# Run most of the common expert two token tiles at a time over four PSUM banks, move the rank counts to another bank, re-cut the arena, and unroll the final scatter-add

A Trainium2 kernel in raw Bass, reviewed for correctness before it was run.

## The reference

~~~python
import numpy as np
import jax
import jax.numpy as jnp
def _softmax(x, axis=-1):
    return jax.nn.softmax(x, axis=axis)
def _gelu(x):
    return jax.nn.gelu(x, approximate=True)
def _silu(x):
    return jax.nn.silu(x)
def _sigmoid(x):
    return jax.nn.sigmoid(x)
def _layernorm(x, axis=-1, eps=1e-05):
    m = jnp.mean(x, axis=axis, keepdims=True)
    v = jnp.var(x, axis=axis, keepdims=True)
    return (x - m) / jnp.sqrt(v + eps)
def _scatter_add(tgt, idx, src, axis=0):
    return tgt.at[idx].add(src)
def _segment_sum(src, seg, n):
    return jax.ops.segment_sum(src, seg, n)
kernel_name = 'mk_vit_tower_d1_tok_img768_r4_48a25b'
def setup_inputs(seed: int=0):
    np.random.seed(seed)
    _w = jnp.asarray
    def _rec_inputs():
        import jax
        import jax.numpy as jnp
        _rk = jax.random.key(seed)
        x = -0.000222058 + 0.999998 * jax.random.normal(jax.random.fold_in(_rk, 1), (64, 3, 96, 96), jnp.float32)
        return x
    x = _rec_inputs()
    def _L0_tok_setup():
        import jax, jax.numpy as jnp
        import numpy as np
        from jax import lax
        HIDDEN = 192
        C_IN = 3
        PATCH = 16
        SIDE = 32
        NUM_PATCHES = SIDE * SIDE
        def _position_ids(nb_h, nb_w):
            boundaries = np.arange(1.0 / SIDE, 1.0, 1.0 / SIDE, dtype=np.float32)
            frac_h = np.arange(0.0, 1.0 - 1e-06, 1.0 / nb_h, dtype=np.float32)
            frac_w = np.arange(0.0, 1.0 - 1e-06, 1.0 / nb_w, dtype=np.float32)
            bh = np.searchsorted(boundaries, frac_h, side='right')
            bw = np.searchsorted(boundaries, frac_w, side='right')
            return jnp.asarray((bh[:, None] * SIDE + bw).reshape(-1), dtype=jnp.int32)
        key = jax.random.key(seed)
        k1, k2, k3 = jax.random.split(key, 3)
        pixel_values = jax.random.normal(k1, (32, C_IN, 128, 128), dtype=jnp.float32)
        conv_w = jax.random.normal(k2, (HIDDEN, C_IN, PATCH, PATCH), dtype=jnp.float32) * 0.02
        conv_b = jnp.zeros((HIDDEN,), dtype=jnp.float32)
        pos_table = jax.random.normal(k3, (NUM_PATCHES, HIDDEN), dtype=jnp.float32) * 0.02
        return {'pixel_values': pixel_values, 'conv_w': conv_w, 'conv_b': conv_b, 'pos_table': pos_table}
    _L0_tok_all = _L0_tok_setup()
    _L0_tok_in = {k: v for k, v in _L0_tok_all.items() if k in ('conv_w', 'conv_b', 'pos_table')}
    del _L0_tok_all
    def _L0_attn_setup():
        import jax, jax.numpy as jnp
        import numpy as np
        NHEAD = 12
        EPS = 1e-05
        def layernorm_nobias(x, gamma):
            mu = jnp.mean(x, axis=-1, keepdims=True)
            var = jnp.var(x, axis=-1, keepdims=True)
            return (x - mu) * jax.lax.rsqrt(var + EPS) * gamma
        key = jax.random.key(seed)
        ks = jax.random.split(key, 10)
        b, l, d = (4, 512, 192)
        s = d ** (-0.5)
        return {'x': jax.random.normal(ks[0], (b, l, d), jnp.float32), 'Wq': jax.random.normal(ks[1], (d, d), jnp.float32) * s, 'Wk': jax.random.normal(ks[2], (d, d), jnp.float32) * s, 'bk': jax.random.normal(ks[3], (d,), jnp.float32) * 0.02, 'Wv': jax.random.normal(ks[4], (d, d), jnp.float32) * s, 'bv': jax.random.normal(ks[5], (d,), jnp.float32) * 0.02, 'gq': jnp.ones((d,), jnp.float32), 'gk': jnp.ones((d,), jnp.float32), 'Wo': jax.random.normal(ks[6], (d, d), jnp.float32) * s, 'bo': jnp.zeros((d,), jnp.float32)}
    _L0_attn_all = _L0_attn_setup()
    _L0_attn_in = {k: v for k, v in _L0_attn_all.items() if k in ('Wq', 'Wk', 'bk', 'Wv', 'bv', 'gq', 'gk', 'Wo', 'bo')}
    del _L0_attn_all
    def _L0_ffn_setup():
        import jax, jax.numpy as jnp
        import numpy as np
        D_MODEL = 192
        D_FF = 768
        N_EXPERTS = 9
        key = jax.random.key(seed)
        ks = jax.random.split(key, 7)
        scale = 0.02
        return {'x': jax.random.normal(ks[0], (2, 256, D_MODEL), jnp.float32), 'Ws': jax.random.normal(ks[1], (D_MODEL, N_EXPERTS), jnp.float32) * scale, 'bs': jnp.zeros((N_EXPERTS,), jnp.float32), 'W1': jax.random.normal(ks[2], (N_EXPERTS, D_MODEL, D_FF), jnp.float32) * scale, 'b1': jnp.zeros((N_EXPERTS, D_FF), jnp.float32), 'W2': jax.random.normal(ks[3], (N_EXPERTS, D_FF, D_MODEL), jnp.float32) * scale, 'b2': jnp.zeros((N_EXPERTS, D_MODEL), jnp.float32)}
    _L0_ffn_all = _L0_ffn_setup()
    _L0_ffn_in = {k: v for k, v in _L0_ffn_all.items() if k in ('Ws', 'bs', 'W1', 'b1', 'W2', 'b2')}
    del _L0_ffn_all
    return {'x': x, 'L0_tok_conv_w': _L0_tok_in['conv_w'], 'L0_tok_conv_b': _L0_tok_in['conv_b'], 'L0_tok_pos_table': _L0_tok_in['pos_table'], 'L0_attn_Wq': _L0_attn_in['Wq'], 'L0_attn_Wk': _L0_attn_in['Wk'], 'L0_attn_bk': _L0_attn_in['bk'], 'L0_attn_Wv': _L0_attn_in['Wv'], 'L0_attn_bv': _L0_attn_in['bv'], 'L0_attn_gq': _L0_attn_in['gq'], 'L0_attn_gk': _L0_attn_in['gk'], 'L0_attn_Wo': _L0_attn_in['Wo'], 'L0_attn_bo': _L0_attn_in['bo'], 'L0_ffn_Ws': _L0_ffn_in['Ws'], 'L0_ffn_bs': _L0_ffn_in['bs'], 'L0_ffn_W1': _L0_ffn_in['W1'], 'L0_ffn_b1': _L0_ffn_in['b1'], 'L0_ffn_W2': _L0_ffn_in['W2'], 'L0_ffn_b2': _L0_ffn_in['b2']}
def reference(x, L0_tok_conv_w, L0_tok_conv_b, L0_tok_pos_table, L0_attn_Wq, L0_attn_Wk, L0_attn_bk, L0_attn_Wv, L0_attn_bv, L0_attn_gq, L0_attn_gk, L0_attn_Wo, L0_attn_bo, L0_ffn_Ws, L0_ffn_bs, L0_ffn_W1, L0_ffn_b1, L0_ffn_W2, L0_ffn_b2):
    import jax
    import jax.numpy as jnp
    def _L0_tok_ref(pixel_values, conv_w, conv_b, pos_table):
        import jax, jax.numpy as jnp
        import numpy as np
        from jax import lax
        HIDDEN = 192
        C_IN = 3
        PATCH = 16
        SIDE = 32
        NUM_PATCHES = SIDE * SIDE
        def _position_ids(nb_h, nb_w):
            boundaries = np.arange(1.0 / SIDE, 1.0, 1.0 / SIDE, dtype=np.float32)
            frac_h = np.arange(0.0, 1.0 - 1e-06, 1.0 / nb_h, dtype=np.float32)
            frac_w = np.arange(0.0, 1.0 - 1e-06, 1.0 / nb_w, dtype=np.float32)
            bh = np.searchsorted(boundaries, frac_h, side='right')
            bw = np.searchsorted(boundaries, frac_w, side='right')
            return jnp.asarray((bh[:, None] * SIDE + bw).reshape(-1), dtype=jnp.int32)
        B, _, H, W = pixel_values.shape
        nb_h, nb_w = (H // PATCH, W // PATCH)
        patches = lax.conv_general_dilated(pixel_values, conv_w, window_strides=(PATCH, PATCH), padding='VALID', dimension_numbers=('NCHW', 'OIHW', 'NCHW'))
        patches = patches + conv_b[None, :, None, None]
        embeddings = patches.reshape(B, HIDDEN, nb_h * nb_w).transpose(0, 2, 1)
        pos_ids = _position_ids(nb_h, nb_w)
        pos_emb = pos_table[pos_ids]
        return embeddings + pos_emb[None, :, :]
    def _L0_attn_ref(x, Wq, Wk, bk, Wv, bv, gq, gk, Wo, bo):
        import jax, jax.numpy as jnp
        import numpy as np
        NHEAD = 12
        EPS = 1e-05
        def layernorm_nobias(x, gamma):
            mu = jnp.mean(x, axis=-1, keepdims=True)
            var = jnp.var(x, axis=-1, keepdims=True)
            return (x - mu) * jax.lax.rsqrt(var + EPS) * gamma
        b, l, d = x.shape
        n = NHEAD
        hd = d // n
        scale = hd ** (-0.5)
        q = layernorm_nobias(x @ Wq.T, gq)
        k = layernorm_nobias(x @ Wk.T + bk, gk)
        v = x @ Wv.T + bv
        q = q.reshape(b, l, n, hd).transpose(0, 2, 1, 3)
        k = k.reshape(b, l, n, hd).transpose(0, 2, 1, 3)
        v = v.reshape(b, l, n, hd).transpose(0, 2, 1, 3)
        scores = jnp.einsum('bnqd,bnkd->bnqk', q, k) * scale
        attn = jax.nn.softmax(scores, axis=-2)
        o = jnp.einsum('bnqk,bnkd->bnqd', attn, v)
        o = o.transpose(0, 2, 1, 3).reshape(b, l, d)
        return o @ Wo.T + bo + x
    def _L0_ffn_ref(x, Ws, bs, W1, b1, W2, b2):
        import jax, jax.numpy as jnp
        import numpy as np
        D_MODEL = 192
        D_FF = 768
        N_EXPERTS = 9
        B, S, d = x.shape
        xt = x.reshape(-1, d)
        route_prob = jax.nn.softmax(xt @ Ws + bs, axis=-1)
        p = jnp.max(route_prob, axis=-1)
        routes = jnp.argmax(route_prob, axis=-1)
        h = jax.nn.gelu(jnp.einsum('td,edf->tef', xt, W1) + b1, approximate=False)
        out = jnp.einsum('tef,efd->ted', h, W2) + b2
        common = out[:, 0, :]
        sel = jnp.take_along_axis(out, routes[:, None, None], axis=1)[:, 0, :]
        scaling = (p / jax.lax.stop_gradient(p))[:, None]
        pe = p[:, None]
        final = jnp.where((routes == 0)[:, None], common * scaling, pe * sel + (1.0 - pe) * common)
        return final.reshape(B, S, d)
    h = _L0_tok_ref(x, L0_tok_conv_w, L0_tok_conv_b, L0_tok_pos_table)
    h = h + _L0_attn_ref(_layernorm(h, axis=-1), L0_attn_Wq, L0_attn_Wk, L0_attn_bk, L0_attn_Wv, L0_attn_bv, L0_attn_gq, L0_attn_gk, L0_attn_Wo, L0_attn_bo)
    h = h + _L0_ffn_ref(_layernorm(h, axis=-1), L0_ffn_Ws, L0_ffn_bs, L0_ffn_W1, L0_ffn_b1, L0_ffn_W2, L0_ffn_b2)
    return h
_drawn_inputs = setup_inputs
def setup_inputs(seed=0):
    import zlib
    import numpy as np
    out = dict(_drawn_inputs(seed))
    spreads = {'L0_tok_conv_b': (0.0, 0.1),
     'L0_attn_gq': (1.0, 0.554),
     'L0_attn_gk': (1.0, 0.2),
     'L0_attn_bo': (0.0, 0.1),
     'L0_ffn_bs': (0.0, 0.8),
     'L0_ffn_b1': (0.0, 0.503),
     'L0_ffn_b2': (0.0, 0.1)}
    factors = {'L0_attn_bk': 8.0, 'L0_attn_bv': 3.746, 'L0_ffn_Ws': 4.257}
    for name, (base, spread) in spreads.items():
        noise = np.random.default_rng([zlib.crc32(name.encode()), seed]).standard_normal(out[name].shape)
        drawn = base * np.exp(spread * noise) if base else spread * noise
        out[name] = jnp.asarray(drawn.astype(out[name].dtype))
    for name, factor in factors.items():
        out[name] = (out[name] * factor).astype(out[name].dtype)
    return out
~~~

## The kernel before

This version passed the check below.

Parts that the change does not touch are left out, as marked.

~~~python
from contextlib import ExitStack
import concourse.bass as bass
from concourse import mybir
F32 = mybir.dt.float32
I32 = mybir.dt.int32
ALU = mybir.AluOpType
ACT = mybir.ActivationFunctionType
AX = mybir.AxisListType
P = 128
IMAGES, CHANNELS, SIDE = 64, 3, 96
PATCH = 16
GRID = SIDE // PATCH
SEQ = GRID * GRID
TOKENS = IMAGES * SEQ
TILES = TOKENS // P
D = 192
DB = D - P
PIXELS = CHANNELS * PATCH * PATCH
KC = PIXELS // P
HEADS, HD = 12, 16
HEADS_A = P // HD
TRIPLE = 3
TRIPLES = HEADS // TRIPLE
TW = TRIPLE * HD
OROWS = P - HD
CLEARED = 5
WARM = 8
DFF = 768
FC = DFF // P
FH = DFF // 2
WCOLS = DFF + FH
EXPERTS = 9
EPS = 1e-5
GROUPS = (TOKENS + (EXPERTS - 1) * (P - 1)) // P
AHEAD = 10
ROW = D + 2
STEP_IMAGES = 2
ROW_PARTS = ((0, 2), (2, 8), (8, TILES))
STEPS = IMAGES // STEP_IMAGES
BASES_FIRST = 12
BASES_SECOND = 16
PAIR_STEPS = STEPS // 2
SPREAD_LAG, SCORE_LAG, WEIGH_LAG = 6, 7, 8
MIXER_START = WEIGH_LAG + 2
UP_START = MIXER_START + AHEAD
MAIN_END = UP_START + TILES + 1
STEP_TOKENS = STEP_IMAGES * SEQ
K3 = TRIPLE * SEQ
TE = TILES * EXPERTS
POS_TABLE_SIDE = 32
CONSTS = {}
# ... lines 52 to 57 left out
NCONST = _at
def tile_at(i, k):
    return 2 * i + k, k % 2, i + k // 2
def vit_kernel(nc, patches, conv_w, conv_b, pos, w_qkv, w_o, gq, gk, w_router, w1, w1_rest, w2, b2, consts, ids, out):
    packed = nc.dram_tensor("packed_tokens", (GROUPS * P, ROW), F32, kind="Internal").ap()
    v_dram = nc.dram_tensor("v_rows", (TOKENS, D), F32, kind="Internal").ap()
    v_by_image = v_dram.rearrange("(n k) d -> k n d", k=SEQ)
    with ExitStack() as ctx:
        def sb(name, cols, dt=F32):
            return ctx.enter_context(nc.sbuf_tensor(name, [P, cols], dt))
        def sem(name):
            return ctx.enter_context(nc.semaphore(name))
        bank = [ctx.enter_context(nc.psum_tensor(f"bank{i}", [P, 512], F32)) for i in range(4)]
        score_banks = [ctx.enter_context(nc.psum_tensor(f"score_banks{i}", [P, 2 * 512], F32)) for i in range(2)]
# ... lines 72 to 79 left out
        H = sb("H", TILES * D)
        QK = sb("QK", 4 * TOKENS)
        CST = sb("CST", NCONST)
        WO = sb("WO", 2 * D)
        WR = sb("WR", 2 * EXPERTS)
        BR = sb("BR", EXPERTS)
        NEGHALF = sb("NEGHALF", 2)
        LOG = sb("LOG", TE)
        KEEP1 = sb("KEEP1", TILES)
        SHARE = sb("SHARE", TILES)
        SLOT = sb("SLOT", TILES, I32)
        IDS = sb("IDS", TILES, I32)
        SLOT_ROWS = sb("SLOT_ROWS", 2 * GROUPS)
        ID = [sb(f"ID{i}", 1, I32) for i in range(2)]
        GROUP_EXPERT = sb("GROUP_EXPERT", GROUPS, I32)
        def const(name, rows=P):
            a, b = CONSTS[name]
            return CST[0:rows, a:b]
        ARENA = sb("ARENA", 5800)
        marks = [0]
        def cut(n):
            a = marks[0]
            marks[0] += n
            assert marks[0] <= 5800
            return ARENA[:, a:a + n]
        PT = [cut(KC * P) for _ in range(2)]
        PT.append(sb("PT2", KC * P)[:, :])
        CW = cut(KC * D)
        WQKV = [cut(3 * D) for _ in range(2)]
        XN = [cut(D) for _ in range(2)]
        QKN = [cut(4 * P) for _ in range(2)]
        VST = [cut(D) for _ in range(2)]
        marks[0] = 0
        HT = [cut(DFF) for _ in range(2)]
        XF = [cut(ROW) for _ in range(2)]
        YR = [cut(D) for _ in range(2)]
        BASE = [cut(D) for _ in range(4)]
        RT = cut(8 * TE)
        RINGS = sb("RINGS", 2800)
        def ring(at, n):
            return [RINGS[:, at + i * n:at + (i + 1) * n] for i in range(2)]
        nk, ns = 2 * STEP_IMAGES * K3, STEP_IMAGES * TRIPLES * SEQ
        KR = ring(0, nk)
        SB = ring(2 * nk, ns)
        PR = ring(2 * (nk + ns), ns)
        XTF = ring(2 * (nk + 2 * ns), 2 * P)
        ZEROS = RINGS[:, 2 * (nk + 2 * ns) + 4 * P:2 * (nk + 2 * ns) + 4 * P + ROW]
        XN2 = sb("XN2", TILES * ROW)
        OR = [sb(f"OR{i}", 2 * P) for i in range(2)]
        XT = [sb(f"XT{i}", 2 * P) for i in range(2)]
        V2 = [sb(f"V2{i}", STEP_IMAGES * D) for i in range(2)]
        VS = [sb(f"VS{i}", STEP_IMAGES * TRIPLES * DB) for i in range(2)]
        NP2 = STEP_IMAGES * TRIPLES
        MX = sb("MX", NP2)
        SM = sb("SM", NP2)
        RC = sb("RC", NP2)
        R2 = [sb(f"R2{i}", TRIPLE * NP2) for i in range(2)]
        GAIN = sb("GAIN", 4)
        HM = sb("HM", TRIPLE)
        PM = sb("PM", TRIPLE)
        GM = sb("GM", 2 * TRIPLE)
        STH = sb("STH", 6)
# ... lines 142 to 145 left out
        STQK = sb("STQK", 12)
        MVH = [sb(f"MVH{i}", 2) for i in range(2)]
        MVQK = [sb(f"MVQK{i}", 4) for i in range(2)]
        RSH = [sb(f"RSH{i}", 1) for i in range(2)]
        RSQK = [sb(f"RSQK{i}", 2) for i in range(2)]
        VE = sb("VE", 3)
        CB = sb("CB", D)
        SMALL = sb("SMALL", 16 * TILES)
        SMALLE = sb("SMALLE", 8 * EXPERTS)
        GCMP = sb("GCMP", GROUPS * EXPERTS)
        QA, QB = QK[:, 0:TOKENS], QK[:, TOKENS:2 * TOKENS]
        KA, KB = QK[:, 2 * TOKENS:3 * TOKENS], QK[:, 3 * TOKENS:4 * TOKENS]
        COMMON = QK[:, 0:2 * TOKENS].rearrange("p (g n) -> p g n", g=2)
        def xn2_rows(t):
            return XN2[:, t * ROW:(t + 1) * ROW]
        def xn2t(t):
            at = (2 + t % 2) * TOKENS + t // 2 * 2 * P
            return QK[:, at:at + 2 * P]
        def single(p):
            return p + SCORE_LAG >= UP_START
        def score_bank(p, par):
            return score_banks[0 if single(p) else par]
        def last_step(token):
            return (token - 1) // STEP_TOKENS + 1
        consts_in = sem("consts_in")
        pos_in = [sem(f"pos_in{i}") for i in range(3)]
        gains_in = sem("gains_in")
        conv_w_in = sem("conv_w_in")
        first_in = sem("first_in")
        first_w_in = sem("first_w_in")
        qkv_w_in = sem("qkv_w_in")
# ... lines 177 to 242 left out
        log_shifted = sem("log_shifted")
        log_exp = sem("log_exp")
        chosen = sem("chosen")
        ranks_done = sem("ranks_done")
        slots_ready = sem("slots_ready")
        groups_ready = sem("groups_ready")
        zeroed = sem("zeroed")
        packed_zeroed = sem("packed_zeroed")
        scattered = sem("scattered")
        xr_in = [sem(f"xr_in{i}") for i in range(2)]
        rows_tagged = sem("rows_tagged")
        slot_rows_in = sem("slot_rows_in")
        id_ready = sem("id_ready")
        y_biased = sem("y_biased")
        y_scaled = sem("y_scaled")
        y_added = [sem(f"y_added{i}") for i in range(2)]
        base_ready = sem("base_ready")
        out_stored = [sem(f"out_stored{i}") for i in range(4)]
        def ride(e):
            e.sem_inc(waited, 1)
        def stages(s, lags, counts):
            return [s - lag if 0 <= s - lag < count else None for lag, count in zip(lags, counts)]
        def two_by_two(e, step, lags, tiles, after=None, counts=None, start=0, outside=0):
            counts = counts or [tiles] * len(lags)
            last = max(lags)
# ... lines 268 to 276 left out
            for s in range(tiles, end):
                step(0, stages(s, lags, counts))
                if after:
                    after(s)
        def each_step(step, lags, counts):
            for s in range(MAIN_END):
                step(s, stages(s, lags, counts))
        block = ctx.enter_context(nc.Block())
        @block.sync
        def _(sp):
# ... lines 287 to 291 left out
            at = KC // 2
            sp.dma_start(PT[0][:, 0:at * P], patches[0, :, 0:at * P]).then_inc(first_in, 16)
            sp.dma_start(CW[:, 0:at * D], conv_w[:, 0:at * D]).then_inc(first_w_in, 16)
            sp.dma_start(PT[0][:, at * P:KC * P], patches[0, :, at * P:KC * P]).then_inc(patch_in[0], 16)
            sp.dma_start(CW[:, at * D:KC * D], conv_w[:, at * D:KC * D]).then_inc(conv_w_in, 16)
            sp.dma_start(CB[:], conv_b).then_inc(pos_in[0], 16)
            load_rows(0)
# ... lines 299 to 308 left out
            def load_up(dst, e, landed):
                sp.dma_start(dst[:, 0:DFF], w1[:, bass.ds(e * DFF, DFF)]).then_inc(landed, 16)
                for g in range(2):
                    sp.dma_start(dst[g * DB:g * DB + DB, DFF:WCOLS],
                                 w1_rest[0:DB, bass.ds(e * DFF + g * FH, FH)]).then_inc(landed, 16)
            def load_group_up(n, par):
                expert = sp.value_load(GROUP_EXPERT[0:1, bass.ds(n, 1)], min_val=0, max_val=EXPERTS - 1)
                load_up(W1R[par], expert, w1_in[par])
            def load_down(e, landed):
                cols = bass.ds(e * FC * D, FC * D)
                sp.dma_start(W2[:, cols], w2[:, cols]).then_inc(landed, 16)
            def load_v2(p, par):
                last_tile = (2 * (p + 1) * STEP_TOKENS - 1) // P
# ... lines 322 to 396 left out
        def _(pe):
# ... lines 398 to 461 left out
            def scores(p, par, k):
# ... lines 463 to 468 left out
                for c in range(2):
                    for n in range(STEP_IMAGES):
                        m, to = c * STEP_IMAGES + n, (n * 2 + c) * SEQ
                        for b in range(2):
                            rows = slice(b * DB, b * DB + TW)
                            queries = QK[rows, c * TOKENS + a * STEP_TOKENS + n * SEQ:c * TOKENS + a * STEP_TOKENS + (n + 1) * SEQ]
                            last = pe.matmul(score_bank(p, par)[0:K3, b * 512 + to:b * 512 + to + SEQ],
                                             KR[par][rows, m * K3:(m + 1) * K3], queries, start=True, stop=True)
                last.then_inc(scores_done, 1)
            def weigh_v(p, par):
                a = 2 * p + par
                pe.wait_ge(vs_ready, a + 1)
                pe.wait_ge(v_copied, projected[0])
                if a >= 1:
                    pe.wait_ge(o_copied, a)
                weighed[0] = a + 1
                for c in range(2):
                    for n in range(STEP_IMAGES):
                        for b in range(2):
# ... lines 488 to 490 left out
                            last = pe.matmul(bank[3][b * DB:b * DB + DB, col:col + SEQ], VS[par][0:K3, at:at + DB],
                                             PR[par][0:K3, m * SEQ:(m + 1) * SEQ], start=True, stop=True)
                last.then_inc(pv_done, 1)
            def project_o(i, k):
                t, par, half = tile_at(i, k)
# ... lines 496 to 507 left out
                pe.matmul(bank[0][:, 0:D], o[0:OROWS, 0:P], WO[0:OROWS, 0:D], start=True, stop=False)
                pe.matmul(bank[0][:, 0:D], o[0:OROWS + 1, P:2 * P], WO[0:OROWS + 1, D:2 * D], start=False, stop=True).then_inc(w_done, 1)
            def ffn_up_first(n, x, w, guard):
                for c in range(FC):
                    g, at = c // (FC // 2), c % (FC // 2) * P
                    if guard and at == 0:
                        pe.wait_ge(gelu_done, 2 * n - 1 + g)
                    pe.matmul(bank[6 + g][:, at:at + P], w[:, c * P:c * P + P], x[:, 0:P],
                              start=at == 0, stop=False, skip_group_check=True)
            def ffn_up_rest(n, x, w):
                for c in range(FC // 2):
                    at = c * P
                    for g in range(2):
# ... lines 521 to 523 left out
                        if c == FC // 2 - 1:
                            last.then_inc(f1_done, 1)
            def ffn_down(n, par, expert):
                for c in range(FC):
                    if c % (FC // 2) == 0:
                        pe.wait_ge(gelu_done, 2 * n + 1 + c // (FC // 2))
                    last = pe.matmul(bank[2 * par][:, 0:D], HT[par][:, c * P:c * P + P], W2[:, bass.ds((expert * FC + c) * D, D)],
                                     start=c == 0, stop=c == FC - 1)
                last.then_inc(y_done, 1)
            def common_down(n):
                if n >= 2:
                    pe.wait_ge(y_used, n - 1)
                if n % 2:
                    pe.wait_ge(qk_normed, TILES)
                else:
                    pe.wait_ge(log_copied, min(n + UP_START - MIXER_START, TILES))
                ffn_down(n, n % 2, 0)
            def route(t):
                s = t + 2 + MIXER_START
                if s < TILES:
                    pe.wait_ge(h_added, s + 1)
                elif s == TILES:
                    pe.wait_ge(b1_ready, 1)
                elif t + 1 < TILES:
                    pe.wait_ge(h2_added, t + 2)
                else:
                    pe.wait_ge(log_copied, t)
                pe.wait_ge(xn2t_saved, t + 1)
                x = xn2t(t)
                pe.matmul(bank[0][:, 0:EXPERTS], x[:, 0:P], WR[:, 0:EXPERTS], start=True, stop=False)
                pe.matmul(bank[0][:, 0:EXPERTS], x[0:DB, P:2 * P], WR[0:DB, EXPERTS:2 * EXPERTS],
                          start=False, stop=True).then_inc(router_done, 1)
            def transpose_group(i, k):
                n, par, half = tile_at(i, k)
                pe.wait_ge(xr_in[par], 16 * (half + 1))
                if k >= 2:
                    pe.wait_ge(ffn_xt, n - 1)
                transpose_tile(XF[par], bank[4 + par]).then_inc(ffn_t_done, 1)
            def transpose_xn2(t):
                pe.wait_ge(xn2_ready, t + 1)
                if t + MIXER_START - 3 < TILES:
                    pe.wait_ge(qkT_copied, t + MIXER_START - 2)
                else:
                    pe.wait_ge(xn2t_saved, t)
                transpose_tile(xn2_rows(t), bank[1]).then_inc(xt1_done, 1)
            def common_up(t):
                if t == 0:
                    pe.wait_ge(common_w_in, 16 * 5)
                pe.wait_ge(s_shifted, 2 * (UP_START - SCORE_LAG))
                pe.wait_ge(xn2t_saved, t + 1)
                ffn_up_first(t, xn2t(t), W1, t >= 1)
            def turn_b1():
                pe.wait_ge(b1_in, 16)
                pe.wait_ge(h2_added, TILES - MIXER_START)
                pe.transpose(bank[0][:, 0:EXPERTS * FC], B1[0:EXPERTS * FC, :],
                             ident[0:EXPERTS * FC, 0:EXPERTS * FC]).then_inc(b1_turned, 1)
            def count_ranks():
                pe.wait_ge(chosen, 1)
                onehot = RT[:, 0:TE]
                pe.wait_ge(s_shifted, STEPS)
                pe.matmul(bank[4][:, 0:TE], const("before"), onehot, start=True, stop=True)
                pe.matmul(bank[5][:, 0:TE], const("ones"), onehot, start=True, stop=True).then_inc(ranks_done, 1)
            def main_step(s, ks):
                kc, kq, kp, kx, k_scores, k_weigh, kw, k1, kr, kf, kh = ks
                if s == TILES:
                    turn_b1()
                if kc is not None:
                    conv(kc, 0, KC // 2)
                if kf is not None:
                    common_up(kf)
                if k_scores is not None:
                    scores(k_scores, 0, k_scores)
                if kc is not None:
                    conv(kc, KC // 2, KC)
                if kf is not None:
                    ffn_up_rest(kf, xn2t(kf), W1)
                if s == MIXER_START + TILES + 2:
                    count_ranks()
                if kq is not None:
                    transpose_qk(0, kq)
                if k_weigh is not None:
                    weigh_v(k_weigh, 0)
                if kp is not None:
                    project_qk(kp)
                if kr is not None:
                    route(kr)
                if kh is not None:
                    common_down(kh)
                if k_scores is not None:
# ... lines 613 to 630 left out
            for n in range(2):
                transpose_group(0, n)
            def group_step(i, ks):
                kt, kf, kh = ks
                if kt is not None and kt >= 2:
                    transpose_group(i, kt)
                if kf is not None:
                    n, par, half = tile_at(i, kf)
                    pe.wait_ge(w1_in[par], 48 * (half + 1))
                    pe.wait_ge(ffn_xt, n + 1)
                    ffn_up_first(TILES + n, XTF[par], W1R[par], True)
# ... lines 642 to 651 left out
        def _(act):
            act.wait_ge(first_w_in, 16)
            for rows, n in ((slice(0, P), P), (slice(P, D + 1), DB + 1)):
                w = WQKV[rows.start // P][0:n]
                act.dma_start(w[:, 0:D], w_qkv[rows, 0:D]).then_inc(qkv_w_in, 16)
                act.dma_start(w[:, D:D + P], w_qkv[rows, D + DB:2 * D]).then_inc(qkv_w_in, 16)
                act.dma_start(w[:, D + P:2 * D], w_qkv[rows, D:D + DB]).then_inc(qkv_w_in, 16)
                act.dma_start(w[:, 2 * D:3 * D], w_qkv[rows, 2 * D:3 * D]).then_inc(qkv_w_in, 16)
            def copy_xt(dst, src):
                act.activation(dst[:, 0:P], src[:, 0:P], ACT.Copy)
# ... lines 662 to 666 left out
            def exp_scores(p, par, k):
                a = 2 * p + par
                act.wait_ge(s_shifted, a + 1)
                if k >= 1:
                    act.wait_ge(pv_done, a - 1)
                act.activation(PR[par][0:K3, :], SB[par][0:K3, :], ACT.Exp, scale=HD ** -0.5).then_inc(exp_done, 1)
            def copy_o(p, par):
# ... lines 674 to 676 left out
                act.activation(o[:, :, bass.ds(a * STEP_TOKENS, STEP_TOKENS)],
                               bank[3][0:OROWS, D:D + 2 * STEP_TOKENS].rearrange("p (c n) -> p c n", c=2),
                               ACT.Copy).then_inc(o_copied, 1)
            def copy_qkT(t):
                act.wait_ge(qkT_done, t + 3)
# ... lines 682 to 694 left out
            def copy_or(t):
                if t == 0:
                    act.wait_ge(set_up, 4)
                act.wait_ge(o_copied, last_step((t + 1) * P))
                if t >= 2:
                    act.wait_ge(w_done, t - 1)
# ... lines 701 to 703 left out
            def copy_xn2(t):
                act.wait_ge(xt1_done, t + 1)
                act.wait_ge(kr_ready, min(STEPS, last_step((t // 2 + 1) * 2 * P)))
                copy_twice(xn2t(t), bank[1]).then_inc(xn2t_saved, 1)
            def gelu(n, par, b1, guard):
                for g in range(2):
                    act.wait_ge(f1_done, 2 * n + 1 + g)
                    if guard and g == 0:
                        act.wait_ge(y_done, n - 1)
                    for c in range(FC // 2):
                        to = g * FH + c * P
                        bias = g * (FC // 2) + c
                        last = act.activation(HT[par][:, to:to + P], bank[6 + g][:, c * P:c * P + P], ACT.Gelu,
                                              bias=b1[:, bias:bias + 1])
                    last.then_inc(gelu_done, 1)
            def main_step(s, ks):
                kx, kv, kq, k_exp, k_o, ko, k1, kg = ks
                if s == TILES:
                    act.wait_ge(b1_turned, 1)
                    act.activation(B1T[:, :], bank[0][:, 0:EXPERTS * FC], ACT.Copy).then_inc(b1_ready, 1)
                if s == MIXER_START + 2 + TILES:
                    act.wait_ge(log_shifted, 1)
                    act.activation(RT[:, 3 * TE:4 * TE], RT[:, 2 * TE:3 * TE], ACT.Exp).then_inc(log_exp, 1)
                if ko is not None:
                    copy_or(ko)
                if kq is not None:
                    copy_qkT(kq)
                if k_exp is not None:
                    exp_scores(k_exp, 0, k_exp)
                if kg is not None:
                    gelu(kg, kg % 2, B1T, kg >= 2)
                if k_o is not None:
                    copy_o(k_o, 0)
                if k1 is not None:
                    copy_xn2(k1)
                if kv is not None:
                    copy_v(kv)
                if kx is not None:
                    copy_xn(kx)
                if k_exp is not None:
                    exp_scores(k_exp, 1, k_exp)
                if k_o is not None:
                    copy_o(k_o, 1)
            each_step(main_step, (1, 2, 4, SCORE_LAG, WEIGH_LAG, MIXER_START, MIXER_START + 1, UP_START),
                      (TILES,) * 3 + (PAIR_STEPS,) * 2 + (TILES,) * 3)
            def copy_group(n, par):
                act.wait_ge(ffn_t_done, n + 1)
                copy_twice(XTF[par], bank[4 + par]).then_inc(ffn_xt, 1)
            def group_step(i, ks):
                kx, kg = ks
                if kx is not None and kx >= 2:
                    n, par, half = tile_at(i, kx)
                    act.wait_ge(f1_done, 2 * (TILES + n - 1))
                    copy_group(n, par)
                if kg is not None:
# ... lines 759 to 765 left out
        def _(dve):
# ... lines 767 to 769 left out
            for par in range(2):
                dve.memset(XT[par][DB:DB + 1, P:2 * P], 1.0).then_inc(set_up, 1)
                if par:
                    dve.memset(QKN[par], 0.0).then_inc(cleared, 1)
# ... lines 774 to 780 left out
            def attention_step(i, m, k_max, d, k_share):
                if k_share is not None:
                    p = tile_at(i, k_share)[0]
                    a = 2 * p + d
                    dve.wait_ge(exp_done, a + 1)
                    dve.reduce_sum(SM[0:K3, :], PR[d][0:K3, :].rearrange("p (m q) -> p m q", q=SEQ), axis=AX.X).then_inc(denom, 1)
                if k_max is not None:
                    b = 2 * k_max + m
# ... lines 789 to 791 left out
                    top = MX[0:K3, :].rearrange("p (b m) -> p b m", b=2)
                    dve.reduce_max(top, scored, axis=AX.X).then_inc(max_ready, 1)
                if k_share is not None:
                    dve.wait_ge(denom, 3 * a + 1)
# ... lines 796 to 886 left out
            def main_step(s, ks):
# ... lines 888 to 907 left out
                if s == TILES + 2:
                    dve.wait_ge(mixer_w_in, 16 * 9)
                    dve.tensor_copy(XN2[:, :].rearrange("p (t w) -> p t w", w=ROW)[:, :, D + 1].bitcast(I32), IDS[:, :]).then_inc(rows_tagged, 1)
                if s == MIXER_START + TILES + 2:
                    slots()
# ... lines 913 to 928 left out
            def te(n):
                return RT[:, n * TE:n * TE + TE]
            def by_tile(ap):
                return ap.rearrange("p (t e) -> p t e", e=EXPERTS)
            def by_expert(ap):
                return ap.rearrange("p (e t) -> p e t", t=TILES)
            def over_e(ap):
                return ap.unsqueeze(2).to_broadcast([P, TILES, EXPERTS])
            def over_t(ap):
                return ap.unsqueeze(1).to_broadcast([P, TILES, EXPERTS])
            def small(n):
# ... lines 940 to 945 left out
            def choose():
                dve.wait_ge(log_copied, TILES)
                then(dve.reduce_max(top, by_tile(LOG[:, :]), axis=AX.X))
                dve.tensor_tensor(by_tile(shifted), by_tile(LOG[:, :]), over_e(top), ALU.subtract).then_inc(log_shifted, 1)
                then(dve.tensor_tensor(by_tile(scratch), by_tile(LOG[:, :]), over_e(top), ALU.is_equal))
                then(dve.tensor_tensor(by_tile(scratch), by_tile(scratch), over_t(const("first")), ALU.mult))
                then(dve.reduce_max(pick, by_tile(scratch), axis=AX.X))
                dve.tensor_tensor(by_tile(onehot), over_t(const("first")), over_e(pick), ALU.is_equal).then_inc(chosen, 1)
            def scatter_shares():
                dve.wait_ge(log_exp, 1)
                then(dve.reduce_sum(total, by_tile(exped), axis=AX.X))
                then(dve.reciprocal(prob, total))
                then(dve.tensor_tensor(SHARE[:, :], prob, is0, ALU.mult))
                rows = XN2[:, :].rearrange("p (t w) -> p t w", w=ROW)
                dve.tensor_tensor(rows[:, :, D], prob, SHARE[:, :], ALU.subtract).then_inc(rows_tagged, 1)
            def keep_shares():
                then(dve.reciprocal(inverse, prob))
                then(dve.tensor_tensor(inverse, prob, inverse, ALU.mult))
                then(dve.tensor_scalar(keep, prob, -1.0, 1.0, ALU.mult, ALU.add))
                then(dve.tensor_tensor(inverse, inverse, keep, ALU.subtract))
                then(dve.tensor_tensor(inverse, inverse, is0, ALU.mult))
                then(dve.tensor_tensor(KEEP1[:, :], keep, inverse, ALU.add))
            def slots():
                dve.wait_ge(ranks_done, 1)
                then(dve.tensor_copy(by_expert(counts), bank[5][:, 0:TE].rearrange("p (t e) -> p e t", e=EXPERTS)))
                then(dve.tensor_tensor_scan(running, const("keep"), counts, 0.0, ALU.mult, ALU.add))
                then(dve.tensor_tensor(before, running, counts, ALU.subtract))
                then(dve.tensor_tensor(by_expert(scratch), by_expert(running)[:, :, TILES - 1].unsqueeze(2).to_broadcast([P, EXPERTS, TILES]),
                                       const("thresholds").unsqueeze(1).to_broadcast([P, EXPERTS, TILES]), ALU.is_gt))
                then(dve.reduce_sum(per_e(0), by_expert(scratch), axis=AX.X))
                then(dve.memset(per_e(0)[:, 0:1], 0.0))
                then(dve.tensor_tensor_scan(per_e(1), const("ones")[:, 0:EXPERTS], per_e(0), 0.0, ALU.mult, ALU.add))
                then(dve.tensor_tensor(per_e(2), per_e(1), per_e(0), ALU.subtract))
                then(dve.tensor_scalar(per_e(3), per_e(2), float(P), None, ALU.mult))
                then(dve.tensor_tensor(by_expert(before), by_expert(before), per_e(3).unsqueeze(2).to_broadcast([P, EXPERTS, TILES]), ALU.add))
                then(dve.tensor_tensor(by_tile(scratch), bank[4][:, 0:TE].rearrange("p (t e) -> p t e", e=EXPERTS),
                                       before.rearrange("p (e t) -> p t e", t=TILES), ALU.add))
                then(dve.tensor_tensor(scratch, scratch, onehot, ALU.mult))
                then(dve.reduce_sum(top, by_tile(scratch), axis=AX.X))
                then(dve.tensor_scalar(pick, by_tile(onehot)[:, :, 0], float(GROUPS * P), None, ALU.mult))
                then(dve.tensor_tensor(top, top, pick, ALU.add))
                dve.tensor_copy(SLOT[:, :], top).then_inc(slots_ready, 1)
            def group_experts():
                cmp = GCMP[0:1, :].rearrange("p (g e) -> p g e", e=EXPERTS)
                then(dve.tensor_tensor(cmp, per_e(1)[0:1, :].unsqueeze(1).to_broadcast([1, GROUPS, EXPERTS]),
                                       const("groups", 1).unsqueeze(2).to_broadcast([1, GROUPS, EXPERTS]), ALU.is_le))
                then(dve.reduce_sum(SMALL[0:1, 8 * TILES:8 * TILES + GROUPS], cmp, axis=AX.X))
                dve.tensor_scalar(GROUP_EXPERT[0:1, :], SMALL[0:1, 8 * TILES:8 * TILES + GROUPS], float(EXPERTS - 1), None,
                                  ALU.min).then_inc(groups_ready, 1)
            def copy_b1(n, par, guard):
                expert = dve.value_load(GROUP_EXPERT[0:1, bass.ds(n, 1)], min_val=0, max_val=EXPERTS - 1)
                if guard:
                    dve.wait_ge(gelu_done, 2 * (TILES + n - 1))
                dve.tensor_copy(B1R[par][:, :], B1T[:, bass.ds(expert * FC, FC)]).then_inc(b1_copied, 1)
            def base(t):
                if t >= 4:
                    dve.wait_ge(out_stored[t % 4], 16 * (t // 4))
                dve.scalar_tensor_tensor(out=BASE[t % 4].rearrange("p (g n) -> p g n", g=2),
                                         in0=COMMON[:, :, t * (D // 2):(t + 1) * (D // 2)], scalar=KEEP1[:, t:t + 1],
                                         in1=H[:, t * D:t * D + D].rearrange("p (g n) -> p g n", g=2),
                                         op0=ALU.mult, op1=ALU.add).then_inc(base_ready, 1)
            def base_tiles(s):
                first = done = 0
# ... lines 1009 to 1020 left out
            each_step(main_step, (0, 1, 2, 3, SCORE_LAG, WEIGH_LAG,
                                  MIXER_START, MIXER_START + 1, MIXER_START + 2, UP_START + 1),
                      (TILES,) * 4 + (PAIR_STEPS,) * 2 + (TILES,) * 4)
            def group_step(i, ks):
                kw, kh = ks
                if kw is not None:
                    n, par, half = tile_at(i, kw)
                    copy_b1(n, par, True)
                if kh is not None:
                    n, par, half = tile_at(i, kh)
                    expert = dve.value_load(GROUP_EXPERT[0:1, bass.ds(n, 1)], min_val=0, max_val=EXPERTS - 1)
                    dve.wait_ge(y_done, TILES + n + 1)
                    if kh >= 2:
                        dve.wait_ge(y_added[par], 16 * half)
                    dve.tensor_tensor(YR[par], bank[2 * par][:, 0:D], B2[:, bass.ds(expert * D, D)], ALU.add).then_inc(y_used, 1)
                    dve.wait_ge(y_used, TILES + n + 1)
                    if kh == 0:
                        dve.wait_ge(slot_rows_in, 16)
                    dve.tensor_scalar(YR[par], YR[par], SLOT_ROWS[:, bass.ds(n * 2, 1)], None, ALU.mult).then_inc(y_scaled, 1)
            two_by_two(dve, group_step, (0, 2), GROUPS, start=2)
        @block.gpsimd
        def _(pool):
# ... lines 1043 to 1081 left out
            def rstd_qk(t):
# ... lines 1083 to 1085 left out
                ride(pool)
                pool.tensor_scalar(VE[:, 1:3], MVQK[t % 2].rearrange("p (j s) -> p j s", s=2)[:, :, 1], EPS, None, ALU.add).then_inc(ve_qk, 1)
                pool.wait_ge(ve_qk, t + 1)
                pool.tensor_tensor(RSQK[t % 2][:, :], VE[:, 1:3], NEGHALF[:, 0:2], ALU.pow).then_inc(qk_rstd, 1)
            def rstd_h2(t):
# ... lines 1091 to 1093 left out
                ride(pool)
                pool.tensor_scalar(VE2[:, :], MVH2[t % 2][:, 1:2], EPS, None, ALU.add).then_inc(ve_h2, 1)
                pool.wait_ge(ve_h2, t + 1)
                pool.tensor_tensor(RSH2[t % 2][:, :], VE2[:, :], NEGHALF[:, 0:1], ALU.pow).then_inc(h2_rstd, 1)
            def zero_packed():
                pool.memset(ZEROS[:, 0:D + 1], 0.0).then_inc(zeroed, 1)
                pool.memset(ZEROS[:, D + 1:ROW].bitcast(I32), TOKENS).then_inc(zeroed, 1)
                pool.wait_ge(zeroed, 3)
                pool.dma_start(packed.rearrange("(g p) d -> p g d", p=P),
                               ZEROS.unsqueeze(1).to_broadcast([P, GROUPS, ROW])).then_inc(packed_zeroed, 16)
            def main_step(s, ks):
                kh, kq, kx, k_spread, k_share0, k_share1, kw = ks
                def do_spread(par):
# ... lines 1107 to 1130 left out
                    add_bias(t, t + 2)
                if s == TILES + WEIGH_LAG:
                    zero_packed()
            each_step(main_step, (0, 2, 1, SPREAD_LAG, SCORE_LAG, WEIGH_LAG, MIXER_START),
                      (TILES,) * 3 + (PAIR_STEPS,) * 3 + (TILES,))
            pool.wait_ge(packed_zeroed, 16)
            pool.wait_ge(slots_ready, 1)
            pool.wait_ge(rows_tagged, 2)
            for t in range(TILES):
                pool.indirect_dma_start(packed, bass.IndirectOffsetOnAxis(ap=SLOT[:, t:t + 1], axis=0),
                                        xn2_rows(t), None,
                                        bounds_check=GROUPS * P - 1, oob_is_err=False).then_inc(scattered, 16)
            def group_step(i, ks):
                kh, = ks
                n, par, half = tile_at(i, kh)
                if kh >= 2:
                    pool.wait_ge(y_added[par], 16 * half)
                pool.tensor_copy(ID[par][:, :], SLOT_ROWS[:, bass.ds(2 * n + 1, 1)].bitcast(I32)).then_inc(id_ready, 1)
                pool.wait_ge(id_ready, n + 1)
                pool.wait_ge(y_scaled, n + 1)
                ride(pool)
                pool.indirect_dma_start(out, bass.IndirectOffsetOnAxis(ap=ID[par][:, 0:1], axis=0), YR[par], None,
                                        bounds_check=TOKENS - 1, oob_is_err=False,
                                        compute_op=ALU.add).then_inc(y_added[par], 16)
            pool.wait_ge(slot_rows_in, 16)
            for ring4 in range(4):
                pool.wait_ge(out_stored[ring4], 16 * len(range(ring4, TILES, 4)))
            two_by_two(pool, group_step, (0,), GROUPS)
def _consts(np):
    c = np.zeros((P, NCONST), np.float32)
    def put(name, value):
        a, b = CONSTS[name]
        c[:, a:b] = value
    put("ident", np.eye(P))
    put("before", np.triu(np.ones((P, P)), 1))
    put("ones", 1.0)
    put("first", np.arange(EXPERTS, 0, -1))
    put("thresholds", np.arange(TILES) * P)
    put("groups", np.arange(GROUPS))
    put("keep", np.tile(np.arange(TILES) > 0, EXPERTS))
# ... lines 1171 to 1179 left out
def kernel(**inputs):
# ... lines 1181 to 1193 left out
    pos = np.tile(pos, (IMAGES, 1)).reshape(TILES, P, D).transpose(1, 0, 2).reshape(P, TILES * D)
    w1 = g["L0_ffn_W1"].transpose(1, 0, 2).reshape(D, EXPERTS * DFF)
    arrays = {
        "patches": x,
        "conv_w": g["L0_tok_conv_w"].reshape(D, KC, P).transpose(2, 1, 0).reshape(P, KC * D),
        "conv_b": np.tile(g["L0_tok_conv_b"], (P, 1)),
# ... lines 1200 to 1208 left out
        "b2": np.tile(g["L0_ffn_b2"].reshape(1, -1), (P, 1)),
# ... lines 1210 to 1214 left out
    args = [nc.dram_tensor(k, v.shape, mybir.dt.from_np(v.dtype), kind="ExternalInput").ap() for k, v in arrays.items()]
    out = nc.dram_tensor("out", (TOKENS, D), F32, kind="ExternalOutput").ap()
# ... lines 1217 to 1220 left out
~~~

## The change

From the fifth tile on, the common expert's up projection and GELU handle two token tiles at once. Each weight load then streams 256 tokens, and each activation covers 256 columns. The score banks that fall idle after attention hold the extra chunks, so the rank counts move to `bank[3]` and the hidden activations get larger arena slots. The final scatter-add takes its row ids straight from `SLOT_ROWS` in an unrolled loop, which removes the `ID` copies and their semaphore.

~~~diff
--- before.py
+++ after.py
@@ -30,8 +30,11 @@
 FH = DFF // 2
 WCOLS = DFF + FH
 EXPERTS = 9
 EPS = 1e-5
+PAIR = 2
+ALONE = 4
+ARENA_COLS = 5912
 GROUPS = (TOKENS + (EXPERTS - 1) * (P - 1)) // P
 AHEAD = 10
 ROW = D + 2
 STEP_IMAGES = 2
@@ -89,19 +92,18 @@
         SHARE = sb("SHARE", TILES)
         SLOT = sb("SLOT", TILES, I32)
         IDS = sb("IDS", TILES, I32)
         SLOT_ROWS = sb("SLOT_ROWS", 2 * GROUPS)
-        ID = [sb(f"ID{i}", 1, I32) for i in range(2)]
         GROUP_EXPERT = sb("GROUP_EXPERT", GROUPS, I32)
         def const(name, rows=P):
             a, b = CONSTS[name]
             return CST[0:rows, a:b]
-        ARENA = sb("ARENA", 5800)
+        ARENA = sb("ARENA", ARENA_COLS)
         marks = [0]
         def cut(n):
             a = marks[0]
             marks[0] += n
-            assert marks[0] <= 5800
+            assert marks[0] <= ARENA_COLS
             return ARENA[:, a:a + n]
         PT = [cut(KC * P) for _ in range(2)]
         PT.append(sb("PT2", KC * P)[:, :])
         CW = cut(KC * D)
@@ -109,9 +111,10 @@
         XN = [cut(D) for _ in range(2)]
         QKN = [cut(4 * P) for _ in range(2)]
         VST = [cut(D) for _ in range(2)]
         marks[0] = 0
-        HT = [cut(DFF) for _ in range(2)]
+        HTP = [cut(PAIR * DFF) for _ in range(2)]
+        HT = [HTP[1][:, i * DFF:(i + 1) * DFF] for i in range(2)]
         XF = [cut(ROW) for _ in range(2)]
         YR = [cut(D) for _ in range(2)]
         BASE = [cut(D) for _ in range(4)]
         RT = cut(8 * TE)
@@ -160,8 +163,14 @@
             return XN2[:, t * ROW:(t + 1) * ROW]
         def xn2t(t):
             at = (2 + t % 2) * TOKENS + t // 2 * 2 * P
             return QK[:, at:at + 2 * P]
+        def xn2t_pair(q):
+            both = QK[:, 2 * TOKENS:4 * TOKENS].rearrange("p (u n) -> p u n", u=PAIR)
+            return both[:, :, q * 2 * P:(q + 1) * 2 * P]
+        def pair_chunk(c):
+            b, at = ((bank[6], 0), (bank[6], 1), (bank[4], 0), (bank[7], 0), (bank[7], 1), (bank[5], 0))[c]
+            return b[:, at * PAIR * P:(at + 1) * PAIR * P]
         def single(p):
             return p + SCORE_LAG >= UP_START
         def score_bank(p, par):
             return score_banks[0 if single(p) else par]
@@ -251,9 +260,8 @@
         scattered = sem("scattered")
         xr_in = [sem(f"xr_in{i}") for i in range(2)]
         rows_tagged = sem("rows_tagged")
         slot_rows_in = sem("slot_rows_in")
-        id_ready = sem("id_ready")
         y_biased = sem("y_biased")
         y_scaled = sem("y_scaled")
         y_added = [sem(f"y_added{i}") for i in range(2)]
         base_ready = sem("base_ready")
@@ -536,9 +544,18 @@
                 if n % 2:
                     pe.wait_ge(qk_normed, TILES)
                 else:
                     pe.wait_ge(log_copied, min(n + UP_START - MIXER_START, TILES))
-                ffn_down(n, n % 2, 0)
+                if n < ALONE:
+                    ffn_down(n, n % 2, 0)
+                    return
+                q, u = n // PAIR, n % PAIR
+                for c in range(FC):
+                    if c % (FC // 2) == 0:
+                        pe.wait_ge(gelu_done, 4 * q + 2 + 2 * (c // (FC // 2)))
+                    last = pe.matmul(bank[2 * u][:, 0:D], HTP[q % 2][:, (c * PAIR + u) * P:(c * PAIR + u + 1) * P],
+                                     W2[:, c * D:(c + 1) * D], start=c == 0, stop=c == FC - 1)
+                last.then_inc(y_done, 1)
             def route(t):
                 s = t + 2 + MIXER_START
                 if s < TILES:
                     pe.wait_ge(h_added, s + 1)
@@ -571,33 +588,53 @@
                     pe.wait_ge(common_w_in, 16 * 5)
                 pe.wait_ge(s_shifted, 2 * (UP_START - SCORE_LAG))
                 pe.wait_ge(xn2t_saved, t + 1)
                 ffn_up_first(t, xn2t(t), W1, t >= 1)
+            def pair_up(q):
+                pe.wait_ge(gelu_done, 4 * q)
+                pe.wait_ge(s_shifted, STEPS)
+                pe.wait_ge(xn2t_saved, PAIR * q + 2)
+                for c in range(FC):
+                    pe.matmul(pair_chunk(c), W1[:, c * P:c * P + P], xn2t_pair(q)[:, :, 0:P],
+                              start=c % 3 != 1, stop=False, skip_group_check=True)
+            def pair_up_rest(q):
+                for c in range(FC // 2):
+                    at = DFF + c * P
+                    for g in range(2):
+                        rows = slice(g * DB, g * DB + DB)
+                        last = pe.matmul(pair_chunk(g * (FC // 2) + c), W1[rows, at:at + P], xn2t_pair(q)[rows, :, P:2 * P],
+                                         start=False, stop=True, skip_group_check=True)
+                        if c == FC // 2 - 1:
+                            last.then_inc(f1_done, PAIR)
             def turn_b1():
                 pe.wait_ge(b1_in, 16)
                 pe.wait_ge(h2_added, TILES - MIXER_START)
                 pe.transpose(bank[0][:, 0:EXPERTS * FC], B1[0:EXPERTS * FC, :],
                              ident[0:EXPERTS * FC, 0:EXPERTS * FC]).then_inc(b1_turned, 1)
             def count_ranks():
                 pe.wait_ge(chosen, 1)
                 onehot = RT[:, 0:TE]
-                pe.wait_ge(s_shifted, STEPS)
-                pe.matmul(bank[4][:, 0:TE], const("before"), onehot, start=True, stop=True)
-                pe.matmul(bank[5][:, 0:TE], const("ones"), onehot, start=True, stop=True).then_inc(ranks_done, 1)
+                pe.wait_ge(o_copied, STEPS)
+                pe.matmul(bank[3][:, 0:TE], const("before"), onehot, start=True, stop=True)
+                pe.matmul(bank[3][:, 2 * P:2 * P + TE], const("ones"), onehot, start=True, stop=True).then_inc(ranks_done, 1)
             def main_step(s, ks):
                 kc, kq, kp, kx, k_scores, k_weigh, kw, k1, kr, kf, kh = ks
                 if s == TILES:
                     turn_b1()
                 if kc is not None:
                     conv(kc, 0, KC // 2)
-                if kf is not None:
+                if kf is not None and kf < ALONE:
                     common_up(kf)
+                elif kf is not None and kf % PAIR == 0:
+                    pair_up(kf // PAIR)
                 if k_scores is not None:
                     scores(k_scores, 0, k_scores)
                 if kc is not None:
                     conv(kc, KC // 2, KC)
-                if kf is not None:
+                if kf is not None and kf < ALONE:
                     ffn_up_rest(kf, xn2t(kf), W1)
+                elif kf is not None and kf % PAIR == 0:
+                    pair_up_rest(kf // PAIR)
                 if s == MIXER_START + TILES + 2:
                     count_ranks()
                 if kq is not None:
                     transpose_qk(0, kq)
@@ -715,8 +752,16 @@
                         bias = g * (FC // 2) + c
                         last = act.activation(HT[par][:, to:to + P], bank[6 + g][:, c * P:c * P + P], ACT.Gelu,
                                               bias=b1[:, bias:bias + 1])
                     last.then_inc(gelu_done, 1)
+            def gelu_pair(q):
+                act.wait_ge(y_done, PAIR * q - 2)
+                for g in range(2):
+                    act.wait_ge(f1_done, 4 * q + 2 * g + 2)
+                    for c in range(g * (FC // 2), (g + 1) * (FC // 2)):
+                        last = act.activation(HTP[q % 2][:, c * PAIR * P:(c + 1) * PAIR * P], pair_chunk(c), ACT.Gelu,
+                                              bias=B1T[:, c:c + 1])
+                    last.then_inc(gelu_done, PAIR)
             def main_step(s, ks):
                 kx, kv, kq, k_exp, k_o, ko, k1, kg = ks
                 if s == TILES:
                     act.wait_ge(b1_turned, 1)
@@ -729,10 +774,12 @@
                 if kq is not None:
                     copy_qkT(kq)
                 if k_exp is not None:
                     exp_scores(k_exp, 0, k_exp)
-                if kg is not None:
+                if kg is not None and kg < ALONE:
                     gelu(kg, kg % 2, B1T, kg >= 2)
+                elif kg is not None and kg % PAIR == 0:
+                    gelu_pair(kg // PAIR)
                 if k_o is not None:
                     copy_o(k_o, 0)
                 if k1 is not None:
                     copy_xn2(k1)
@@ -966,9 +1013,9 @@
                 then(dve.tensor_tensor(inverse, inverse, is0, ALU.mult))
                 then(dve.tensor_tensor(KEEP1[:, :], keep, inverse, ALU.add))
             def slots():
                 dve.wait_ge(ranks_done, 1)
-                then(dve.tensor_copy(by_expert(counts), bank[5][:, 0:TE].rearrange("p (t e) -> p e t", e=EXPERTS)))
+                then(dve.tensor_copy(by_expert(counts), bank[3][:, 2 * P:2 * P + TE].rearrange("p (t e) -> p e t", e=EXPERTS)))
                 then(dve.tensor_tensor_scan(running, const("keep"), counts, 0.0, ALU.mult, ALU.add))
                 then(dve.tensor_tensor(before, running, counts, ALU.subtract))
                 then(dve.tensor_tensor(by_expert(scratch), by_expert(running)[:, :, TILES - 1].unsqueeze(2).to_broadcast([P, EXPERTS, TILES]),
                                        const("thresholds").unsqueeze(1).to_broadcast([P, EXPERTS, TILES]), ALU.is_gt))
@@ -977,9 +1024,9 @@
                 then(dve.tensor_tensor_scan(per_e(1), const("ones")[:, 0:EXPERTS], per_e(0), 0.0, ALU.mult, ALU.add))
                 then(dve.tensor_tensor(per_e(2), per_e(1), per_e(0), ALU.subtract))
                 then(dve.tensor_scalar(per_e(3), per_e(2), float(P), None, ALU.mult))
                 then(dve.tensor_tensor(by_expert(before), by_expert(before), per_e(3).unsqueeze(2).to_broadcast([P, EXPERTS, TILES]), ALU.add))
-                then(dve.tensor_tensor(by_tile(scratch), bank[4][:, 0:TE].rearrange("p (t e) -> p t e", e=EXPERTS),
+                then(dve.tensor_tensor(by_tile(scratch), bank[3][:, 0:TE].rearrange("p (t e) -> p t e", e=EXPERTS),
                                        before.rearrange("p (e t) -> p t e", t=TILES), ALU.add))
                 then(dve.tensor_tensor(scratch, scratch, onehot, ALU.mult))
                 then(dve.reduce_sum(top, by_tile(scratch), axis=AX.X))
                 then(dve.tensor_scalar(pick, by_tile(onehot)[:, :, 0], float(GROUPS * P), None, ALU.mult))
@@ -1139,24 +1186,18 @@
             for t in range(TILES):
                 pool.indirect_dma_start(packed, bass.IndirectOffsetOnAxis(ap=SLOT[:, t:t + 1], axis=0),
                                         xn2_rows(t), None,
                                         bounds_check=GROUPS * P - 1, oob_is_err=False).then_inc(scattered, 16)
-            def group_step(i, ks):
-                kh, = ks
-                n, par, half = tile_at(i, kh)
-                if kh >= 2:
-                    pool.wait_ge(y_added[par], 16 * half)
-                pool.tensor_copy(ID[par][:, :], SLOT_ROWS[:, bass.ds(2 * n + 1, 1)].bitcast(I32)).then_inc(id_ready, 1)
-                pool.wait_ge(id_ready, n + 1)
-                pool.wait_ge(y_scaled, n + 1)
-                ride(pool)
-                pool.indirect_dma_start(out, bass.IndirectOffsetOnAxis(ap=ID[par][:, 0:1], axis=0), YR[par], None,
-                                        bounds_check=TOKENS - 1, oob_is_err=False,
-                                        compute_op=ALU.add).then_inc(y_added[par], 16)
             pool.wait_ge(slot_rows_in, 16)
             for ring4 in range(4):
                 pool.wait_ge(out_stored[ring4], 16 * len(range(ring4, TILES, 4)))
-            two_by_two(pool, group_step, (0,), GROUPS)
+            for n in range(GROUPS):
+                pool.wait_ge(y_scaled, n + 1)
+                ride(pool)
+                row_ids = SLOT_ROWS[:, 2 * n + 1:2 * n + 2].bitcast(I32)
+                pool.indirect_dma_start(out, bass.IndirectOffsetOnAxis(ap=row_ids, axis=0), YR[n % 2], None,
+                                        bounds_check=TOKENS - 1, oob_is_err=False,
+                                        compute_op=ALU.add).then_inc(y_added[n % 2], 16)
 def _consts(np):
     c = np.zeros((P, NCONST), np.float32)
     def put(name, value):
         a, b = CONSTS[name]
~~~

## The check

The check is the build for the chip, then a run in the instruction-level simulator with its race detector on. The run must end, and the outputs must be finite and agree with the reference within bounds. The ways it can end:

A. it passes
B. a data race: two accesses to the same memory (SBUF, PSUM or DRAM) that nothing orders, a PSUM bank conflict among them
C. a semaphore race: a wait that different increments can meet, or an increment or clear that is not ordered with a wait and can change what the wait sees
D. deadlock or hang: instructions wait on each other for ever, whether the build finds the cycle, the simulator stops, or the run times out
E. NaN or inf turns up in an output or on the way
F. wrong values: finite, but they differ from the reference by more than the check allows
G. a read of memory that was never written or still holds another tile's data, or an access out of bounds
H. the build refuses the kernel: no space, an operand or instruction that the hardware rules do not allow, or a check of the builder such as low-precision accumulation
I. the chip stops the program with an error

## The review, before the run

**Arena reuse (highest risk, since every later cut moves).** The first-phase cuts are PT 0–1536, CW 1536–2688, WQKV 2688–3840, XN 3840–4224, QKN 4224–5248 and VST 5248–5632. The new second-phase cuts are HTP 0–3072, XF to 3460, YR to 3844, BASE to 4612 and RT to 5908, within 5912.
- `HT` now lies over CW and the start of WQKV. ACT's first write waits for `f1_done`, which PE raises at step 20. The last convolution is at step 17. The last projection must be at step 19, because `copy_v` runs at lag 2.
- RT now lies over QKN and VST. It is first written after `log_copied` reaches 18. That needs the last `weigh_v`, hence the last `load_v2`, hence all V stores finished. QKN's last transpose is about step 21.
- BASE, YR and XF are used later still.

**PSUM.** `pair_up` writes banks 6, 4, 7 and 5, first at step 24. The last scores are at step 22, and `pe.wait_ge(s_shifted, STEPS)` covers their readers. `pe.wait_ge(gelu_done, 4 * q)` covers the previous GELU on all four banks. `start=c % 3 != 1` starts each bank exactly once. Chunks 1 and 4 land on bits already cleared by chunks 0 and 3, so they overwrite, which agrees with the Trainium skill's "PSUM — Partial Sum Buffer". In `pair_up_rest` the two row tiles always hit different banks: 6/7, 6/7, 4/5.

`count_ranks` uses `bank[3]` columns 0–162 and 256–418. `o_copied >= STEPS` follows all ACT reads of that bank, V copies included. The second `start=True` clears bits, not data. No shown later code writes bank 3. `transpose_group` reuses banks 4 and 5 only after `common_down(17)` waited for `gelu_done` 36.

**Counts.** Four single tiles bring `f1_done` and `gelu_done` to 8. Seven pairs add 4 each, giving 36 = 2·18, so the expert groups' waits still line up. For q=2, GELU waits for `f1_done` 10 and 12, and the down projection waits for `gelu_done` 10 and 12. The group guard of 35 is simply met at 36.

**HTP reuse.** `act.wait_ge(y_done, PAIR * q - 2)` gives 4 for q=3, so tiles 2 and 3 in `HT` have been read. It gives 6 for q=4, so pair 2 has been read. Group 18 writes `HT[0]` after `y_done` 17, and tiles 14 and 15 in `HTP[1]` need only 16.

**Deadlock.** `pair_up(q)` at step 20+2q needs tile 2q+1 saved, which happens at step 12+2q. GELU needs a down projection from step 18+2q. At step 30 `pair_up(5)` precedes `count_ranks` and depends only on the GELU of step 28. No cycle.

**Layout.** For t=2q+u, `xn2t(t)` starts at (2+u)·TOKENS+256q, which is exactly `xn2t_pair`. GELU stores chunk c, tile u at (2c+u)·128, where `common_down` reads it. The W1 remainder is at `DFF + c * P` in row half g, with bias column c. All are right, and the arithmetic is otherwise unchanged.

**Scatter-add.** Dropping the pool's own `y_added` wait is safe. `y_scaled >= n+1` follows DVE's wait for transfer n−2 on the same `YR`, and transfers n and n−1 could already overlap before. `SLOT_ROWS` is guarded by `slot_rows_in`, and column 2n+1 is still the id. The rows of different groups stay distinct.

**Space.** About 450 bytes per partition more; a rough sum of all the kernel's tensors is near 182 KiB.

**Least trusted.** The builder's rules are the doubt. `pair_up` gives a moving operand of shape [128, 2, 128] to an output of [128, 256]; the element counts agree at 256, but the shapes differ. Engine instructions now raise semaphores by `PAIR` rather than 1. The indirect offset is a bitcast column of a float tensor. The hardware fits the access pattern (step 2304, 256 columns), and bitcasting such a column was already done, so a refusal looks unlikely.

Chances: A 76%, B 6%, C 2%, D 3%, E 1%, F 3%, G 2%, H 6%, I 1%.

Forecast: A.

## The result

The version passed the check. It also gave the right result on a Trainium2 chip.

## Which parts matter

Each of these was run through the same check:

- the change without its part at lines 583 to 600 (from `pe.wait_ge(s_shifted, STEPS)`) of the kernel before: read memory that it had not written, or went out of bounds ("RuntimeError: Attempt to read data for psum tensor score_banks1 (id: 6) accessed memory that's partially uninitialized")

## Why

**Producer and consumer of the paired hidden layer.** Single tiles write columns 0–383 of `bank[6]` and `bank[7]`. `gelu_pair` reads all 512 columns of both banks, plus 256 columns each of `bank[4]` and `bank[5]`. `pair_up` fills exactly that set.

The one run with a part left out bears on this. Lines 583 to 600 hold PE's choice between `common_up` and `pair_up`, and the bank change in `count_ranks`. Without them, PE keeps running single tiles.

After tile 4, `f1_done` would still reach 10, so `act.wait_ge(f1_done, 4 * q + 2 * g + 2)` passes for q=2. Chunk 0 is then written, but chunk 1 takes columns 256–511 of `bank[6]`, where no single tile wrote 384–511. The tool reports `score_banks1` as "partially uninitialized". This fits if `bank[6]` lies in `score_banks1`. That mapping is in omitted lines and is inferred from `single` and `score_bank`. By the code's counts the slip would give no hang; the run stopped at this read before it could show that.

**Accumulation bits.** Banks 6 and 7 hold two chunks each. `start=c % 3 != 1` starts chunks 0, 2, 3 and 5, which is once per bank. Chunks 1 and 4 find their bits cleared and overwrite. A start on chunk 1 would clear chunk 0's bits, and `pair_up_rest` would overwrite its partial sum instead of adding. That follows from the Trainium skill's "PSUM — Partial Sum Buffer"; not run.

**Bank reuse.** `pe.wait_ge(s_shifted, STEPS)` frees the score banks. `pe.wait_ge(gelu_done, 4 * q)` frees all four banks from the previous GELU. When the first half's `f1_done` rises, PE still has only chunk 5 to write, in `bank[5]`, while ACT reads banks 6 and 4.

**Hidden activations.** `HT` is cut from `HTP[1]`, and the choice matters. Pair 2 writes `HTP[0]` after `act.wait_ge(y_done, PAIR * q - 2)`, which is only 2, so that wait alone does not show that tiles 2 and 3 have been read from `HT`. Pair 3 writes `HTP[1]` after `y_done` 4, when all four single tiles are read. With `HT` in `HTP[0]`, pair 2 could overwrite tile 3, whose down projection follows `pair_up_rest(2)` in PE's order if `common_down` runs one step after the up projection (that lag is in an omitted line); not run.

**Counts.** Four single tiles give 8 on `f1_done` and `gelu_done`. Seven pairs add 4 each, giving 36 = 2·18. Raising by 1 instead of `PAIR` would leave pair 2 at 10, and the wait for 12 would never be met; not run.

**Rank counts.** `count_ranks` stands in step 30, after `pair_up(5)` in PE's code, so banks 4 and 5 then hold chunks that GELU may not have read. `bank[3]` is free after `pe.wait_ge(o_copied, STEPS)`, and columns 0–161 and 256–417 are disjoint. Both are complete one-matmul groups, so the second start loses nothing. Leaving only the counts in banks 4 and 5 was not run. The run above does not isolate it, since it stopped at `score_banks1`.

**Scatter-add.** `pool.wait_ge(y_scaled, n + 1)` implies that DVE has passed `dve.wait_ge(y_added[par], 16 * half)` for the earlier transfer on the same `YR`. Two transfers of one parity are therefore never in flight together. Row ids come from `SLOT_ROWS`, which no line shown rewrites after `slot_rows_in`.

**Arena.** `HT` now overlaps CW and part of WQKV. PE's own order and `f1_done` put the first GELU write after the convolutions and projections. Some of those lags are in omitted lines, so the pass confirms them more than the printed text does.

## On a chip

This version also gave the right result on a Trainium2 chip, so the doubt that a simulator pass would leave is largely closed for the case that ran. The code keeps the two row tiles of `pair_up_rest` in different banks and guards reuse with `gelu_done`. Nothing shown says how many chip runs or input seeds were tried.

## The review in hindsight

The forecast A was right. Three steps decided it.

- The first was the count of `f1_done` and `gelu_done` through four single tiles and seven pairs to 36.
- The second was the check that `start=c % 3 != 1` starts each bank once.
- The third was the reuse check on `HTP`, worked out with `y_done` values for q=3, q=4 and group 18.

The doubt it trusted least, a refusal of the [128, 2, 128] moving operand or of increments by `PAIR`, did not come about.

One case was left unstated. The reuse check skips q=2, where `y_done` is only 2. That case is safe because pair 2 writes `HTP[0]` while `HT` lies in `HTP[1]`. The review also did not compare the columns that GELU reads with the columns PE writes in each bank, which is what the run with a part left out came to depend on. Neither gap changes the verdict.

## What to carry to other kernels

When work is batched two tiles at a time, change the writer and the reader of each bank together, and compare the exact columns written with those read. In the run with the PE part left out, the reader met PSUM that was partly unwritten. By the code's arithmetic the semaphore counts would still have agreed there, so matching counts alone do not show that the data is there. Where several accumulation groups on disjoint columns are open at once in the same quadrants of one PSUM bank, start only the first one issued there, since a later start clears the other groups' bits.
